# A change to a kernel

A Trainium2 kernel in raw Bass. Each change is traced through the code before it is run; then its result is given, and at the end why.

## The inputs

From the reference program:

~~~python
kernel_name = 'mk_gnn_resnorm_d4_gnn_r32_4737c1'
~~~

The reference program's inputs, by name, type and shape:

~~~text
x: float32 [3125, 128]
src: int32 [103125]
dst: int32 [103125]
edge_attr_3: float32 [103125, 3]
edge_attr_64: float32 [103125, 64]
edge_weight: float32 [103125]
edge_weight1: float32 [103125, 1]
L0_gnn_We1: float32 [64, 128]
L0_gnn_be1: float32 [128]
L0_gnn_We2: float32 [128, 128]
L0_gnn_be2: float32 [128]
L0_gnn_Wt: float32 [1, 128]
L0_gnn_bt: float32 [128]
L0_gnn_Wn1: float32 [256, 128]
L0_gnn_bn1: float32 [128]
L0_gnn_Wn2: float32 [128, 128]
L0_gnn_bn2: float32 [128]
L1_gnn_Wq: float32 [128, 128]
L1_gnn_bq: float32 [128]
L1_gnn_Wk: float32 [128, 128]
L1_gnn_bk: float32 [128]
L1_gnn_Wv: float32 [128, 128]
L1_gnn_bv: float32 [128]
L1_gnn_We1: float32 [128, 1]
L1_gnn_be1: float32 [128]
L1_gnn_We2: float32 [8, 128]
L1_gnn_be2: float32 [8]
L1_gnn_Wo: float32 [128, 128]
L1_gnn_bo: float32 [128]
L1_gnn_ln_g: float32 [128]
L1_gnn_ln_b: float32 [128]
L2_gnn_w_self: float32 [128, 128]
L2_gnn_b_self: float32 [128]
L2_gnn_w_neigh: float32 [128, 128]
L2_gnn_b_neigh: float32 [128]
L3_gnn_W: float32 [128, 128]
L3_gnn_b: float32 [128]
~~~

## The kernel

This version passes the check below. Parts that the changes do not touch are left out, as marked.

~~~python
from contextlib import ExitStack
import numpy as np
import concourse.bass as bass
from concourse import mybir
F32 = mybir.dt.float32
BF16 = mybir.dt.bfloat16
F16 = mybir.dt.float16
I32 = mybir.dt.int32
ALU = mybir.AluOpType
ACT = mybir.ActivationFunctionType
AX = mybir.AxisListType.X
P = 125
K = 15
GK = 3
G = K // GK
C = 128
H = 8
# ... lines 18 to 24 stand in the diff
def bcast(ap, n):
    return ap.unsqueeze(2).to_broadcast([ap.shape[0], ap.shape[1], n])
def rows(ap, a):
    return ap.unsqueeze(1).to_broadcast([ap.shape[0], a, ap.shape[1]])
class Gnn:
    def __init__(self, nc, ins, out):
        self.nc, self.ins, self.out = nc, ins, out
        self.N = ins["x"].shape[0]
        self.E = ins["src"].shape[0]
        self.NB = self.N // P
        self.S = self.E // (P * K)
        assert self.N == P * self.NB and self.E == P * K * self.S
        self.used, self.names = [], {}
# ... lines 38 to 40 left out
    def sbuf(self, name, shape, dt):
        return self.nc.sbuf_tensor(self.unique(name), shape, dt)
    def psum(self, name, shape, dt):
        return self.nc.psum_tensor(self.unique(name), shape, dt)
    def sem(self, ctx, name):
        s = ctx.enter_context(self.nc.semaphore(name))
        self.used.append(s)
        return s
# ... lines 49 to 55 left out
def load_and_lay_out(g, ctx):
    nc, ins, NB, S, N = g.nc, g.ins, g.NB, g.S, g.N
    def sb(name, shape, dt=F32):
        t = ctx.enter_context(g.sbuf(name, shape, dt))
        tensors[name] = t
        return t
# ... lines 62 to 89 left out
    ones = sb("ones", [C, C])
# ... lines 91 to 95 left out
    with ExitStack() as ph:
# ... lines 97 to 102 left out
        block = ph.enter_context(nc.Block())
# ... lines 104 to 109 left out
        def _(pool):
            pool.memset(ident[:], 0.0).then_inc(pool_step, 1)
            pool.memset(ones[:], 1.0).then_inc(pool_step, 1)
# ... lines 113 to 115 left out
            pool.affine_select(out=ident[:], in_=ident[:], compare_op=ALU.not_equal, fill=1.0, base=0,
                               pattern=[[-1, C]], channel_multiplier=1).then_inc(pool_ready, 1)
            pool.affine_select(out=lower[:], in_=lower[:], compare_op=ALU.is_gt, fill=0.0, base=0,
                               pattern=[[-1, P]], channel_multiplier=1).then_inc(pool_ready, 1)
            pool.iota(part_i[:], pattern=[[0, 1]], base=N, channel_multiplier=1).then_inc(pool_ready, 1)
# ... lines 121 to 137 left out
def mark_duplicates(g):
    nc, S, N = g.nc, g.S, g.N
    with ExitStack() as ph:
# ... lines 141 to 145 left out
        for key in ("dst", "src"):
# ... lines 147 to 152 left out
            with block:
# ... lines 154 to 165 left out
                def _(dve):
                    dve.sem_inc(compared, 1)
                    per = 3 * G + 4
                    with dve.Fori(0, S) as s:
# ... lines 170 to 172 left out
                        for i in range(G):
                            dve.wait_ge(rows_ready, s * G + (i + 1))
                            dve.tensor_tensor(same[:], key_ps[:, :, 0:P], bcast(key_slot[:, i * GK:(i + 1) * GK], P),
                                              ALU.is_equal).then_inc(chain, 1)
# ... lines 177 to 193 left out
def node_linear(g, name, src, outs):
# ... lines 195 to 197 left out
    with ExitStack() as ph:
# ... lines 199 to 205 left out
        copied = g.sem(ph, name + "_copied")
        product_ready = g.sem(ph, name + "_product_ready")
        stored = g.sem(ph, name + "_stored")
        block = ph.enter_context(nc.Block())
        @block.scalar
        def _(act):
            with act.Fori(0, NB // B) as i:
                act.wait_ge(turned_ready, i + 1)
                act.copy(stage[:], src[:, bass.ds(i * B, B), :]).then_inc(staged, 1)
        @block.tensor
        def _(pe):
            pe.sem_inc(turned_ready, 1)
            with pe.Fori(0, NB // B) as i:
                pe.wait_ge(staged, i + 1)
                pe.wait_ge(copied, i + 1)
# ... lines 221 to 223 left out
                pe.wait_ge(copied, i + 2)
                pe.wait_ge(stored, i + 1)
# ... lines 226 to 230 left out
        def _(dve):
            dve.sem_inc(copied, 1)
            dve.sem_inc(stored, 1)
            with dve.Fori(0, NB // B) as i:
                dve.wait_ge(turned_ready, i + 2)
                dve.tensor_copy(turned[:], turn_ps[:, 0:B, 0:P]).then_inc(copied, 1)
# ... lines 237 to 240 left out
                ins.then_inc(stored, 1)
# ... lines 242 to 245 left out
        block = ph.enter_context(g.nc.Block())
# ... lines 247 to 251 left out
class Chain:
    def __init__(self, eng, sem):
        self.eng, self.sem, self.n = eng, sem, 0
# ... lines 255 to 267 left out
        block = ph.enter_context(nc.Block())
# ... lines 269 to 290 left out
        block = ph.enter_context(g.nc.Block())
# ... lines 292 to 301 left out
        block = ph.enter_context(nc.Block())
# ... lines 303 to 318 left out
class Scatter:
    def __init__(self, g, ph, key):
        nc = g.nc
        self.g, self.key_f, self.once = g, g.t[key + "_f"], g.t[key + "_once"]
        sb = lambda name, shape, dt=F32: ph.enter_context(g.sbuf(name, shape, dt))
        self.key_slot = sb("key_slot", [P, K])
        self.once_slot = sb("once_slot", [P, K], I32)
        self.same = sb("same", [P, K, P])
        self.msg = sb("msg", [P, K, W])
        self.tile_sums = sb("tile_sums", [P, K, W])
        self.key_ps = ph.enter_context(g.psum("key_ps", [P, GK + 1, 128], F32))
        self.sum_ps = ph.enter_context(g.psum("sum_ps", [P, 512], F32))
        sem = lambda name: g.sem(ph, name)
        self.keys_staged, self.key_rows, self.same_ready = sem("keys_staged"), sem("key_rows"), sem("same_ready")
        self.msg_ready, self.summed, self.sums_out = sem("msg_ready"), sem("summed"), sem("sums_out")
        self.once_staged, self.rows_out, self.tick = sem("once_staged"), sem("rows_out"), sem("tick")
        self.scattered, self.base = g.scattered, g.scattered_so_far
        g.scattered_so_far += 16 * g.S * (K // TABLES)
# ... lines 337 to 340 left out
    def compare(self, dve, s):
        for i in range(G):
            at = slice(i * GK, (i + 1) * GK)
# ... lines 344 to 399 left out
class Gather:
    def __init__(self, g, ph, name, table, key, arrived=0):
        self.table, self.key_i = table, g.t[key + "_i"]
        self.slot = ph.enter_context(g.sbuf(name + "_slot", [P, K], I32))
        self.got = ph.enter_context(g.sbuf(name + "_got", [P, K, C], F32))
        self.staged = g.sem(ph, name + "_staged")
        self.used = g.sem(ph, name + "_used")
        self.tick = g.sem(ph, name + "_tick")
        self.arrived, self.base = g.arrived[arrived], g.arrived_so_far[arrived]
        g.arrived_so_far[arrived] += 16 * GK * g.S
# ... lines 410 to 421 left out
def edges_l0(g):
    nc, S = g.nc, g.S
# ... lines 424 to 427 left out
    with ExitStack() as ph:
        sb = lambda name, shape: ph.enter_context(g.sbuf(name, shape, F32))
        ps = lambda name: ph.enter_context(g.psum(name, [C, 512], F32))
# ... lines 431 to 438 left out
        ea_ps, h1_ps, ts_ps, ef_ps, pre_ps = ps("ea_ps"), ps("h1_ps"), ps("ts_ps"), ps("ef_ps"), ps("pre_ps")
        sem = lambda name: g.sem(ph, name)
# ... lines 441 to 444 left out
        block = ph.enter_context(nc.Block())
# ... lines 446 to 491 left out
        def _(act):
# ... lines 493 to 495 left out
            with act.Fori(0, S) as s:
                for i in range(G):
                    at = slice(i * GK, (i + 1) * GK)
# ... lines 499 to 501 left out
                    act.activation(gateT[:, at, :].rearrange("c k p -> c (k p)"), ts_ps[:, 0:GK * P], ACT.Sigmoid,
                                   bias=t["L0_gnn_bt"][:, 0:1]).then_inc(gate_out, 1)
# ... lines 504 to 507 left out
                for i in range(G):
                    at = slice(i * GK, (i + 1) * GK)
# ... lines 510 to 515 left out
        def _(dve):
# ... lines 517 to 521 left out
            with dve.Fori(0, S) as s:
                sc.stage_keys(dve, s)
                for i in range(G):
                    at = slice(i * GK, (i + 1) * GK)
# ... lines 526 to 531 left out
                for i in range(G):
                    at = slice(i * GK, (i + 1) * GK)
# ... lines 534 to 556 left out
def edges_l1_scores(g):
    nc, S, t = g.nc, g.S, g.t
    len_dram = g.ins["edge_weight1"].rearrange("(s n) o -> s (n o)", n=P * K)
    with ExitStack() as ph:
        sb = lambda name, shape: ph.enter_context(g.sbuf(name, shape, F32))
# ... lines 562 to 568 left out
        sem = lambda name: g.sem(ph, name)
        row_in, spread, hid_out = sem("row_in"), sem("spread"), sem("hid_out")
        bias_ready, chain, scored = sem("bias_ready"), sem("chain"), sem("scored")
        block = ph.enter_context(nc.Block())
# ... lines 573 to 604 left out
        def _(dve):
# ... lines 606 to 609 left out
            with dve.Fori(0, S) as s:
                for i in range(G):
                    at = slice(i * GK, (i + 1) * GK)
# ... lines 613 to 646 left out
    nc, S = g.nc, g.S
    with ExitStack() as ph:
        sb = lambda name: ph.enter_context(g.sbuf(name, [P, S * K], F32))
# ... lines 650 to 653 left out
        block = ph.enter_context(nc.Block())
# ... lines 655 to 683 left out
def head_maximum(g):
    nc = g.nc
    with ExitStack() as ph:
# ... lines 687 to 689 left out
        ps = ph.enter_context(g.psum("max_ps", [P, 2, 512], F32))
        dve_step, pe_step = g.sem(ph, "max_dve"), g.sem(ph, "max_pe")
        block = ph.enter_context(nc.Block())
# ... lines 693 to 703 left out
        def _(pe):
# ... lines 705 to 707 left out
            pe.matmul(ps[:, 1, 0:H], g.t["ones"][0:H, 0:P], diag[:], start=True, stop=True).then_inc(pe_step, 1)
def edges_simple(g, table, key_from, key_to, weighted):
    nc, S, t = g.nc, g.S, g.t
    with ExitStack() as ph:
# ... lines 712 to 716 left out
        block = ph.enter_context(nc.Block())
# ... lines 718 to 731 left out
        def _(dve):
# ... lines 733 to 736 left out
            with dve.Fori(0, S) as s:
# ... lines 738 to 743 left out
                for i in range(G):
                    at = slice(i * GK, (i + 1) * GK)
                    dve.wait_ge(ga.arrived[i], 16 * GK * s + (ga.base + 16 * GK))
# ... lines 747 to 761 left out
        def _(pool):
# ... lines 763 to 773 left out
            for u in range(TABLES):
                pool.wait_ge(sc.scattered[u], sc.base + 16 * S * (K // TABLES))
    g.clear_semaphores()
def on_vector(g, steps):
    with ExitStack() as ph:
        done = g.sem(ph, "step_done")
        block = ph.enter_context(g.nc.Block())
        @block.vector
        def _(dve):
            for n, (who, f) in enumerate(steps):
                if who == "dve":
                    if n:
                        dve.wait_ge(done, n)
                    f(dve).then_inc(done, 1)
            dve.wait_ge(done, len(steps))
        @block.scalar
        def _(act):
            for n, (who, f) in enumerate(steps):
                if who == "act":
                    if n:
                        act.wait_ge(done, n)
                    f(act).then_inc(done, 1)
def attention_out(g, ph, tables):
    nc, NB, t = g.nc, g.NB, g.t
    x = t["x_sb"]
    sb = lambda name, shape: ph.enter_context(g.sbuf(name, shape, F32))
    total = sb("total", [P, NB, W])
    part = [sb(f"part{i}", [P, NB, W]) for i in range(2)]
# ... lines 802 to 812 left out
    layer_norm(g, scr, hid, scale=t["L1_gnn_ln_g"], shift=t["L1_gnn_ln_b"])
# ... lines 814 to 841 left out
def general_gnn(g):
    nc, N, NB, S, t = g.nc, g.N, g.NB, g.S, g.t
    x, count, dinv = t["x_sb"], g.count, g.dinv
    sb = lambda c, name, shape: c.enter_context(g.sbuf(name, shape, F32))
# ... lines 846 to 852 left out
    with ExitStack() as ph:
        total = sb(ph, "total", [P, NB, W])
        part = [sb(ph, f"part{i}", [P, NB, W]) for i in range(2)]
# ... lines 856 to 887 left out
    with ExitStack() as ph:
        total = sb(ph, "total", [P, NB, W])
        part = [sb(ph, f"part{i}", [P, NB, W]) for i in range(2)]
# ... lines 891 to 900 left out
    with ExitStack() as lay:
# ... lines 902 to 911 left out
        part = [sb(lay, f"part{i}", [P, NB, W]) for i in range(2)]
        hid = sb(lay, "hid", [P, NB, C])
        collect_sums(g, total, part, g.sums)
        convolution_out(g, total[:, :, 0:C], h3, hid)
    g.clear_semaphores()
def windows(g, ctx):
    nc, S, ins, t = g.nc, g.S, g.ins, g.t
    L = P * K
    keep = lambda name, shape, dt=F32: ctx.enter_context(g.sbuf(name, shape, dt))
    t["rank_f"] = keep("rank_f", [P, S, K])
    t["cell_f"] = keep("cell_f", [P, S, K])
    t["block_f"] = keep("block_f", [P, S, K])
# ... lines 924 to 930 stand in the diff
    t["be2_3"] = keep("be2_3", [3, GK * H], BF16)
    t["ones_b"] = keep("ones_b", [3, P], BF16)
    t["fast_ok"] = keep("fast_ok", [1, 1], I32)
    dram = lambda name, shape, dt=F32: nc.dram_tensor(name, shape, dt, kind="Internal").ap()
# ... lines 935 to 939 left out
    with ExitStack() as ph:
        sb = lambda name, shape, dt=F32: ph.enter_context(g.sbuf(name, shape, dt))
        raw = sb("raw", [S, L], I32)
# ... lines 943 to 951 left out
        loaded, chain, pool_done = g.sem(ph, "win_loaded"), g.sem(ph, "win_chain"), g.sem(ph, "win_pool")
        ready, stored, back = g.sem(ph, "win_ready"), g.sem(ph, "win_stored"), g.sem(ph, "win_back")
        turned, consts_in = g.sem(ph, "win_turned"), g.sem(ph, "win_consts_in")
        ints = sb("ints", [P, S, K], I32)
        quot, over, hi6 = sb("quot", [P, S, K]), sb("over", [P, S, K]), sb("hi6", [P, S, K])
# ... lines 957 to 963 stand in the diff
            sp.dma_start(raw[:], ins["dst"].rearrange("(s n) -> s n", n=L)).then_inc(loaded, 16)
            sp.dma_start(row["time"][:], ins["edge_weight"].rearrange("(s n) -> s n", n=L)).then_inc(loaded, 16)
            sp.dma_start(row["len"][:], ins["edge_weight1"].rearrange("(s n) o -> s (n o)", n=L)).then_inc(loaded, 16)
            sp.wait_ge(ready, 1)
            sp.dma_start(rank_dram, rank[:]).then_inc(stored, 16)
            sp.dma_start(first_dram, change[:]).then_inc(stored, 16)
            sp.dma_start(g.rank_rows, rank_b[:].rearrange("s k p -> s (k p)")).then_inc(stored, 16)
            sp.wait_ge(stored, 48)
            sp.dma_start(t["rank_f"][:], rank_dram.rearrange("s (p k) -> p s k", k=K)).then_inc(back, 16)
            sp.dma_start(firsts[:], first_dram.rearrange("s (p k) -> p s k", k=K)).then_inc(back, 16)
            sp.wait_ge(ready, 2)
            for j in range(3):
                sp.dma_start(g.time9[:, 3 * j:3 * j + 3, :], parts["time"][:]).then_inc(stored, 16)
                sp.dma_start(g.len9[:, 3 * j:3 * j + 3, :], parts["len"][:]).then_inc(stored, 16)
                sp.dma_start(wt9_dram[:, j, :].unsqueeze(0), wparts["Wt_row"][:]).then_inc(stored, 16)
                sp.dma_start(we9_dram[:, j, :].unsqueeze(0), wparts["We1_row"][:]).then_inc(stored, 16)
            sp.dma_start(be3_dram.unsqueeze(0), bparts[:]).then_inc(stored, 16)
            sp.wait_ge(stored, 48 + 13 * 16)
# ... lines 982 to 984 left out
                sp.dma_start(t["be2_3"][:, k * H:(k + 1) * H], be3_dram).then_inc(consts_in, 16)
            sp.wait_ge(consts_in, (2 + GK) * 16)
# ... lines 987 to 993 stand in the diff
            pe.transpose(flag_ps[0:1, 0:S], bad[:], t["ident"][0:S, 0:S]).then_inc(turned, 1)
        @block.vector
        def _(dve):
# ... lines 997 to 1006 left out
            link(dve.tensor_scalar(worse[:], rank[:, L - 1:L], float(R) - 0.5, None, ALU.is_gt))
# ... lines 1008 to 1010 left out
            dve.tensor_copy(rank_b[:], rank[:].rearrange("s (p k) -> s k p", k=K)).then_inc(ready, 1)
# ... lines 1012 to 1027 left out
            dve.sem_inc(ready, 1)
            dve.wait_ge(pool_done, 1)
            link(dve.tensor_copy(t["iota_h"][:], iota_i[:]))
# ... lines 1031 to 1039 left out
            link(dve.tensor_tensor(t["block_f"][:], quot[:], hi6[:], ALU.subtract))
# ... lines 1041 to 1043 left out
            link(dve.scalar_tensor_tensor(out=t["cell_f"][:], in0=over[:], scalar=float(R), in1=t["rank_f"][:],
                                          op0=ALU.mult, op1=ALU.add))
# ... lines 1046 to 1063 left out
def wait_count(eng, sem, n):
    if not isinstance(n, int) or n > 0:
        eng.wait_ge(sem, n)
def slots(eng, S, slot, ahead, apart=2):
# ... lines 1068 to 1075 left out
    for i in range(G):
        slot(S - 1, i)
def on(stage, s, i, lag, S):
# ... lines 1079 to 1084 stand in the diff
    D = ea_dram.shape[3]
    table = g.fast_sums[0][0]
    with ExitStack() as ph:
        sb = lambda name, shape, dt=F32: ph.enter_context(g.sbuf(name, shape, dt))
        ps = lambda name: ph.enter_context(g.psum(name, [C, 512], F32))
        sem = lambda name: g.sem(ph, name)
# ... lines 1091 to 1093 left out
        xa, xa_slot = sb("xa_got", [P, K, C]), sb("xa_slot", [P, K], I32)
        msg = sb("msg", [P, K, C])
        ones_f, ones_b = sb("onehot_f", [P, K, R]), sb("onehot_b", [P, K, R], BF16)
        sumT = sb("sumT", [C, R])
        found = sb("found", [R, 4])
        spare = sb("spare", [R, 1])
# ... lines 1100 to 1106 stand in the diff
        h1_ready, h1_out, ef_ready, ef_out = sem("h1_ready"), sem("h1_out"), sem("ef_ready"), sem("ef_out")
        pre_ready, added, msg_ready = sem("pre_ready"), sem("added"), sem("msg_ready")
        onehot, summed, sumT_out, row_ready = sem("onehot"), sem("summed"), sem("sumT_out"), sem("row_ready")
        found_out, chain, slot_ready, row_out = sem("found_out"), sem("chain"), sem("slot_ready"), sem("row_out")
# ... lines 1111 to 1116 left out
        block = ph.enter_context(nc.Block())
# ... lines 1118 to 1120 left out
        def _(sp):
            def clear(tab, done):
                sp.dma_start(tab.rearrange("(p j) c -> p (j c)", p=P), t["zeros"][:, 0:26 * tab.shape[1]])\
                    .then_inc(done, 16)
            def load(s, i, n):
                wait_count(sp, ea_turned, n - G + 1)
                sp.dma_start(ea[:, grp(i), :], ea_dram[bass.ds(s, 1), :, grp(i), :].rearrange("o p k c -> p (o k) c"))\
                    .then_inc(ea_in[i], 16)
                wait_count(sp, ts_spread, n - G + 1)
                at = slice(i * GK * P, (i + 1) * GK * P)
# ... lines 1131 to 1142 stand in the diff
                pe.wait_ge(ea_in[i], 16 * s + 16)
                wait_count(pe, eaT_out, n)
                pe.sem_inc(tick, 1)
# ... lines 1146 to 1163 left out
            def before_relu(s, i, n):
                pe.wait_ge(ef_out, n + 1)
                wait_count(pe, added, n)
                for k in range(GK):
                    ins = pe.matmul(pre_ps[0:P, k * C:(k + 1) * C], efT[:, i * GK + k, :], t["Wn1_edge"][:],
                                    start=True, stop=True)
                ins.then_inc(pre_ready, 1)
            def add_up(s, i, n):
                pe.wait_ge(onehot, n + 1)
                pe.wait_ge(msg_ready, n + 1)
                if i == 0:
                    wait_count(pe, sumT_out, s)
# ... lines 1176 to 1188 stand in the diff
                on(turn, s, i, 4, S)
# ... lines 1190 to 1198 stand in the diff
        def _(act):
            def turned_out(s, i, n):
                act.wait_ge(ea_turned, n + 1)
                act.copy(flat(eaT, i), ea_ps[0:D, 0:GK * P]).then_inc(eaT_out, 1)
            def gate(s, i, n):
                act.wait_ge(ts_spread, n + 1)
                wait_count(act, ef_out, n - G + 1)
                act.activation(flat(gateT, i), ts_ps[:, 0:GK * P], ACT.Sigmoid, bias=t["L0_gnn_bt"][:, 0:1])\
                    .then_inc(gate_out, 1)
            def hidden(s, i, n):
                act.wait_ge(h1_ready, n + 1)
                act.activation(flat(h1T, i), h1_ps[:, 0:GK * P], ACT.Relu, bias=t["L0_gnn_be1"][:, 0:1])\
                    .then_inc(h1_out, 1)
            def message(s, i, n):
                act.wait_ge(added, n + 1)
                wait_count(act, summed, n - G + 1)
                act.activation(msg[:, grp(i), :], xa[:, grp(i), :], ACT.Relu).then_inc(msg_ready, 1)
            def sums_out(s, i, n):
                act.wait_ge(summed, s * G + G)
                wait_count(act, row_ready, s)
                act.copy(sumT[:], sum_ps[:, 0:R]).then_inc(sumT_out, 1)
            def rows_out(s, i, n):
                act.wait_ge(row_ready, s + 1)
                wait_count(act, scattered, s_base + 16 * s)
                act.copy(out_rows[:, 0:C], row_ps[0:R, 0:C]).then_inc(row_out, 1)
# ... lines 1224 to 1229 stand in the diff
                if i == 2:
                    on(rows_out, s, i, -G, S)
                on(message, s, i, 1, S)
# ... lines 1233 to 1243 stand in the diff
                dve.wait_ge(chain, c + 1)
                dve.scalar_tensor_tensor(out=spare[:], in0=spare[:], scalar=t["trash"][0:R, 0:1], in1=found[:, 0:1],
                                         op0=ALU.mult, op1=ALU.add).then_inc(chain, 1)
                dve.wait_ge(chain, c + 2)
                dve.tensor_tensor(spare[:], spare[:], found[:, 1:2], ALU.add).then_inc(chain, 1)
                dve.wait_ge(chain, c + 3)
                wait_count(dve, scattered, s_base + 16 * s)
                dve.tensor_copy(out_rows[:, C:C + 1], found[:, 3:4])
                dve.tensor_copy(t["node_i"][:, bass.ds(s, 1)], spare[:]).then_inc(chain, 1)
                dve.wait_ge(chain, c + 4)
                dve.tensor_copy(node_slot[:], spare[:]).then_inc(slot_ready, 1)
            def ranks(s, i, n):
                wait_count(dve, summed, n - G + 1)
                rank = t["rank_f"][:, bass.ds(s, 1), grp(i)].rearrange("p o k -> p (o k)")
                dve.tensor_tensor(ones_f[:, grp(i), :], rows(t["iota_r"][:], GK), bcast(rank, R), ALU.is_equal)
                dve.tensor_tensor(ones_b[:, grp(i), :], rows(t["iota_r"][:], GK), bcast(rank, R), ALU.is_equal)\
# ... lines 1260 to 1266 left out
            def add_node(s, i, n):
                dve.wait_ge(pre_ready, n + 1)
                dve.wait_ge(arrived[i], 16 * GK * s + (a_base + 16 * GK))
                dve.tensor_tensor(flat(xa, i), pre_ps[0:P, 0:GK * C], flat(xa, i), ALU.add).then_inc(added, 1)
            def stage(s, i, n):
# ... lines 1272 to 1281 stand in the diff
            slots(dve, S, slot, G)
            nodes_out(S - 1, 0, 0)
        @block.gpsimd
        def _(pool):
# ... lines 1286 to 1293 left out
            def scatter(s, i, n):
                pool.wait_ge(slot_ready, s + 1)
                pool.wait_ge(row_out, s + 1)
# ... lines 1297 to 1309 left out
class Expand:
    def __init__(self, g, ph, table):
        nc, self.g, self.table = g.nc, g, table
        sb = lambda name, shape, dt=F32: ph.enter_context(g.sbuf(name, shape, dt))
        self.rank_row, self.onehotT = sb("rank_row", [R, K * P], BF16), sb("onehotT", [R, K, P], BF16)
        self.got, self.slot = sb("rows_got", [R, 3 * C], BF16), sb("rows_slot", [R, 1], I32)
        self.now = sb("rows_now", [R, 3 * C], BF16)
        self.ps = [ph.enter_context(g.psum(f"spread_ps{b}", [P, 512], F32)) for b in range(2)]
        sem = lambda name: g.sem(ph, name)
        self.row_in = [sem(f"rank_in{i}") for i in range(G)]
        self.ready, self.spread, self.used = sem("onehotT_ready"), sem("rows_spread"), sem("rows_used")
        self.staged, self.tick, self.copied = sem("rows_staged"), sem("rows_tick"), sem("rows_copied")
        self.arrived, self.base = g.arrived[1][0], g.window_arrived
        g.window_arrived += 16 * g.S
    def load(self, sp, s, i, n):
        wait_count(sp, self.ready, n - G + 1)
        at = slice(i * GK * P, (i + 1) * GK * P)
        sp.dma_start(self.rank_row[:, at], self.g.rank_rows[bass.ds(s, 1), at].rearrange("o n -> (o n)").partition_broadcast(R))\
            .then_inc(self.row_in[i], 16)
    def onehot(self, dve, s, i, n):
        dve.wait_ge(self.row_in[i], 16 * s + 16)
        wait_count(dve, self.spread, n - G + 1)
        dve.tensor_scalar(self.onehotT[:, i * GK:(i + 1) * GK, :].rearrange("r k p -> r (k p)"),
                          self.rank_row[:, i * GK * P:(i + 1) * GK * P], self.g.t["part_f"][0:R, 0:1], None, ALU.is_equal)\
            .then_inc(self.ready, 1)
    def stage(self, dve, s, i, n):
        wait_count(dve, self.arrived, self.base + 16 * s if not isinstance(s, int) or s > 0 else 0)
        dve.tensor_copy(self.slot[:], self.g.t["node_i"][:, bass.ds(s, 1)]).then_inc(self.staged, 1)
    def gather(self, pool, s, i, n):
        pool.wait_ge(self.staged, s + 1)
        wait_count(pool, self.copied, s)
# ... lines 1341 to 1343 left out
    def copy(self, act, s, i, n):
        act.wait_ge(self.arrived, 16 * s + (self.base + 16))
        wait_count(act, self.spread, s * G)
        act.copy(self.now[:], self.got[:]).then_inc(self.copied, 1)
    def product(self, pe, s, i, n):
        if i == 0:
            pe.wait_ge(self.copied, s + 1)
        pe.wait_ge(self.ready, n + 1)
        wait_count(pe, self.used, n if i == 0 else n - 1)
        for k in range(GK):
            for j in range(3):
# ... lines 1355 to 1422 stand in the diff
        len_ps = ph.enter_context(g.psum("len_ps", [C, 512], F32))
        bias_ps = [ph.enter_context(g.psum(f"bias_ps{b}", [P, GK, H], F32)) for b in range(2)]
# ... lines 1425 to 1428 left out
        block = ph.enter_context(nc.Block())
        grp = lambda i: slice(i * GK, (i + 1) * GK)
        @block.sync
        def _(sp):
            def load(s, i, n):
                wait_count(sp, spread, n - G + 1)
                at = slice(i * GK * P, (i + 1) * GK * P)
                sp.dma_start(row[:, at], g.len9[bass.ds(s, 1), :, at].rearrange("o j n -> (o j) n")).then_inc(row_in[i], 16)
                ex.load(sp, s, i, n)
# ... lines 1438 to 1443 left out
            sp.wait_ge(ct.stored, 16 * S)
        @block.tensor
        def _(pe):
# ... lines 1447 to 1456 left out
            def bias(s, i, n, k):
# ... lines 1458 to 1470 left out
        def _(act):
            def hidden(s, i, n):
                act.wait_ge(spread, n + 1)
                wait_count(act, bias_ready, n - G + 1)
                act.activation(hidT[:, grp(i), :].rearrange("c k p -> c (k p)"), len_ps[:, 0:GK * P],
                               ACT.Silu, bias=t["L1_gnn_be1"][:, 0:1]).then_inc(hid_out, 1)
# ... lines 1477 to 1486 left out
        def _(dve):
            def score(s, i, n):
                dve.wait_ge(ex.spread, n + 1)
                dve.wait_ge(arrived[i], 16 * GK * s + (a_base + 16 * GK))
                dve.tensor_tensor(prod[:], q[:, grp(i), :],
                                  ex.ps[i % 2][:, 0:GK * C].rearrange("p (k c) -> p k c", k=GK), ALU.mult)\
                    .then_inc(ex.used, 1)
            def reduce(s, i, n):
                dve.wait_ge(ex.used, n + 1)
# ... lines 1496 to 1503 left out
            def cut_off(s, i, n):
                dve.wait_ge(scored, n + 1)
                dve.tensor_tensor(g.scores[:, bass.ds(s * K + i * GK, GK), :], dots[:, grp(i), :],
                                  bcast(g.cut[:, bass.ds(s * K + i * GK, GK)], H), ALU.mult).then_inc(cut_done, 1)
# ... lines 1508 to 1523 left out
        def _(pool):
            def gather(s, i, n):
                pool.wait_ge(staged, n + 1)
                wait_count(pool, ex.used, n - G + 1)
# ... lines 1528 to 1532 left out
            def slot(s, i):
                on(gather, s, i, 0, S)
                if i == G - 2:
                    on(lambda *a: ex.gather(pool, *a), s, i, G, S)
            ex.gather(pool, 0, 0, 0)
            slots(pool, S, slot, 0)
    g.clear_semaphores()
def fast_l1_messages(g):
    nc, S, t = g.nc, g.S, g.t
    tables = g.fast_sums[1]
    T = len(tables)
    assert T == GK
    BEYOND = 8192.0
    assert g.N + P < BEYOND
# ... lines 1547 to 1553 stand in the diff
        msg, tile_sums = sb("msg", [P, K, W]), sb("tile_sums", [P, K, W])
        key_ps = ph.enter_context(g.psum("key_ps", [P, GK + 1, 128], F32))
        sum_ps = [ph.enter_context(g.psum(f"sum_ps{b}", [P, 512], F32)) for b in range(2)]
        exp_in, exp_out, staged, key_rows = sem("exp_in"), sem("exp_out"), sem("staged"), sem("key_rows")
        compared, counted, spare_out, once_ready = sem("compared"), sem("counted"), sem("spare_out"), sem("once_ready")
        summed, sums_out, tick = sem("summed"), sem("sums_out"), sem("pool_tick")
# ... lines 1560 to 1562 left out
        block = ph.enter_context(nc.Block())
# ... lines 1564 to 1569 left out
        def _(sp):
# ... lines 1571 to 1576 left out
            sp.wait_ge(ct.stored, 16 * S)
        @block.tensor
        def _(pe):
# ... lines 1580 to 1587 left out
            def tile_products(s, i, n):
                pe.wait_ge(compared, n + 1)
                pe.wait_ge(ex.used, n + 1)
# ... lines 1591 to 1594 left out
                ins.then_inc(summed, 1)
# ... lines 1596 to 1602 left out
        def _(act):
            def weights(s, i, n):
                act.wait_ge(exp_in, n + 1)
                wait_count(act, summed, n - G + 1)
                act.activation(msg[:, grp(i), C:W], below[:, grp(i), :], ACT.Exp).then_inc(exp_out, 1)
            def sums_of(s, i, n):
                act.wait_ge(summed, n + 1)
# ... lines 1610 to 1623 left out
        def _(dve):
# ... lines 1625 to 1629 left out
            def compare(s, i, n):
                dve.wait_ge(key_rows, n + 1)
                wait_count(dve, summed, n - G + 1)
                dve.tensor_tensor(same[:, grp(i), :], key_ps[:, 0:GK, 0:P], bcast(key_slot[:, grp(i)], P),
                                  ALU.is_equal).then_inc(compared, 1)
# ... lines 1635 to 1654 left out
            def weigh(s, i, n):
                dve.wait_ge(ex.spread, n + 1)
                dve.wait_ge(exp_out, n + 1)
                wait_count(dve, summed, n - G + 1)
                dve.tensor_tensor(
                    msg[:, grp(i), 0:C].rearrange("p k (h d) -> p k h d", h=H),
                    ex.ps[i % 2][:, 0:GK * C].rearrange("p (k h d) -> p k h d", k=GK, h=H),
                    msg[:, grp(i), C:W].unsqueeze(3).to_broadcast([P, GK, H, C // H]), ALU.mult).then_inc(ex.used, 1)
# ... lines 1663 to 1706 left out
def fast_sum_neighbours(g, x3, weight, tables):
    nc, S, NB, t = g.nc, g.S, g.NB, g.t
    WB = 5
    CB = 5
# ... lines 1711 to 1713 left out
    with ExitStack() as ph:
        sb = lambda name, shape, dt=F32: ph.enter_context(g.sbuf(name, shape, dt))
        sem = lambda name: g.sem(ph, name)
        counts = sb("counts_in", [P, WB, NB * R], F16)
        aggT, out_rows, slot = sb("aggT", [C, WB * R]), sb("agg_rows", [R, WB, C]), sb("agg_slot", [R, WB], I32)
        agg_ps = [ph.enter_context(g.psum(f"agg_ps{b}", [C, 512], F32)) for b in range(1)]
        row_ps = ph.enter_context(g.psum("agg_row_ps", [R, 2, 512], F32))
        loaded = [sem(f"counts_loaded{c}") for c in range(chunks)]
        used, agg_out, row_ready, row_out = sem("counts_used"), sem("agg_out"), sem("agg_row_ready"), sem("agg_row_out")
# ... lines 1723 to 1727 left out
        block = ph.enter_context(nc.Block())
# ... lines 1729 to 1732 left out
        def _(sp):
            def body(s, before, last):
                for c in range(chunks):
                    if before:
                        sp.wait_ge(used, (s - 1) * chunks + (c + 1))
                    at = slice(c * CB * R, (c + 1) * CB * R)
# ... lines 1739 to 1742 left out
        def _(pe):
            def body(s, before, last):
# ... lines 1745 to 1753 left out
                pe.wait_ge(row_out, s + 1)
# ... lines 1755 to 1760 left out
        def _(dve):
            def body(s, before, last):
                if before:
                    sent(dve, s)
                dve.tensor_copy(slot[:], t["node_i"][:, bass.ds(s * WB, WB)]).then_inc(staged, 1)
                dve.wait_ge(used, s * chunks + chunks)
                dve.tensor_copy(aggT[:], agg_ps[0][:, 0:WB * R]).then_inc(agg_out, 1)
# ... lines 1768 to 1770 left out
        def _(act):
            def body(s, before, last):
# ... lines 1773 to 1775 left out
                act.copy(out_rows[:], row_ps[:].rearrange("r b (w c) -> r (b w) c", c=C)[:, 0:WB, :]).then_inc(row_out, 1)
            act.sem_inc(row_out, 1)
            edge_loop(act, steps, body, 1)
        @block.gpsimd
        def _(pool):
            def body(s, before, last):
                pool.wait_ge(staged, s + 1)
                pool.wait_ge(row_out, s + 2)
# ... lines 1784 to 1799 left out
        block = ph.enter_context(g.nc.Block())
# ... lines 1801 to 1815 left out
def fast_gnn(g):
    nc, N, NB, S, t = g.nc, g.N, g.NB, g.S, g.t
    x, count, dinv = t["x_sb"], g.count, g.dinv
    sb = lambda c, name, shape, dt=F32: c.enter_context(g.sbuf(name, shape, dt))
    with ExitStack() as ph:
        xa = sb(ph, "xa_sb", [P, NB, C])
        node_linear(g, "xa", x, [(t["Wn1_node"], t["L0_gnn_bn1"], xa)])
# ... lines 1823 to 1828 stand in the diff
        collect_sums(g, total, None, g.fast_sums[0])
        on_vector(g, [
            ("dve", lambda e: e.tensor_copy(count[:], total[:, :, C:C + 1].rearrange("p j o -> p (j o)"))),
# ... lines 1832 to 1837 left out
    with ExitStack() as lay:
        g.scores = sb(lay, "scores", [P, S * K, H])
        g.top = sb(lay, "top", [P, H])
        with ExitStack() as ph:
            qkv = [sb(ph, n, [P, NB, C]) for n in ("q_sb", "k_sb", "v_sb")]
            left = sb(ph, "left", [P, NB, C])
            k3, v3 = sb(ph, "k3", [P, NB, 3, C], BF16), sb(ph, "v3", [P, NB, 3, C], BF16)
            node_linear(g, "qkv", x, [(t[f"L1_gnn_W{n}_T"], t[f"L1_gnn_b{n}"], o) for n, o in zip("qkv", qkv)])
            for f, parts in ((qkv[1], k3), (qkv[2], v3)):
                split_features(g, f[:], [parts[:, :, j, :] for j in range(3)] + [left[:]])
            spare = t["zeros"][:].bitcast(BF16)[:, 0:3 * C].unsqueeze(1)
            to_table(g, [(g.q, qkv[0]), (g.k3[0:N, :], k3[:].rearrange("p j a c -> p j (a c)")),
                         (g.v3[0:N, :], v3[:].rearrange("p j a c -> p j (a c)")),
                         (g.k3[N:N + P, :], spare), (g.v3[N:N + P, :], spare)])
        with ExitStack() as ph:
            g.cut = sb(ph, "cut", [P, S * K])
            cutoff(g)
# ... lines 1855 to 1861 stand in the diff
        attention_out(g, ph, g.fast_sums[1])
    with ExitStack() as ph:
        x3, left = sb(ph, "x3", [P, NB, 3, C], BF16), sb(ph, "left", [P, NB, C])
# ... lines 1865 to 1867 left out
    with ExitStack() as ph:
        total, scr = sb(ph, "total", [P, NB, C]), sb(ph, "scr", [P, NB, C])
        part, per = sb(ph, "part", [P, NB, C]), sb(ph, "per", [P, NB])
        collect_sums(g, total, [part], g.fast_sums[2])
        degrees(g, per)
        on_vector(g, [
# ... lines 1874 to 1880 left out
    with ExitStack() as lay:
# ... lines 1882 to 1891 left out
        total, part = sb(lay, "total", [P, NB, C]), sb(lay, "part", [P, NB, C])
        collect_sums(g, total, [part], g.fast_sums[3])
        convolution_out(g, total[:], self_loop, part)
def gnn(nc, ins, out):
    g = Gnn(nc, ins, out)
    N, NB, S = g.N, g.NB, g.S
    table = lambda name, n, w, dt=F32: nc.dram_tensor(name, (n, w), dt, kind="Internal").ap()
    g.xa, g.q, g.k, g.v = (table(n + "_table", N, C) for n in ("xa", "q", "k", "v"))
    g.k3, g.v3 = table("k3_table", N + P, 3 * C, BF16), table("v3_table", N + P, 3 * C, BF16)
# ... lines 1901 to 1904 left out
    g.counts = nc.dram_tensor("counts_dram", (S, P, NB * R), F16, kind="Internal").ap()
    with ExitStack() as ctx:
        g.scattered = [ctx.enter_context(nc.semaphore(f"scattered{u}")) for u in range(TABLES)]
        g.arrived = [[ctx.enter_context(nc.semaphore(f"arrived{w}{i}")) for i in range(G)] for w in range(2)]
# ... lines 1909 to 1946 left out
~~~

## The check

Each version is built for the chip and then run in the instruction-level simulator with its race detector on. The run must end, and the outputs must be finite and agree with the reference within bounds. A version can fail by a data race, a semaphore race, a deadlock, NaN or inf, wrong values, a read of memory that it has not written, or a refusal by the build. The simulator fills memory that was never written with NaN and refuses most reads of bytes that still belong to an earlier tile.

## Change 1, to the kernel above

~~~diff
--- before.py
+++ after.py
@@ -18,7 +18,7 @@
 W = C + H
 TABLES = 5
 R = 64
-HALF = (13, 12)
+PARTS = (4, 8, 13)
 FLAG_STEP = 9
 LN_EPS = 1e-5
 CUTOFF = 5.0
@@ -924,7 +924,7 @@
     t["first4"] = keep("first4", [P, S * K, 4], BF16)
     t["node_i"] = keep("node_i", [R, S + 1], I32)
     t["iota_r"] = keep("iota_r", [P, R])
-    t["iota_h"] = keep("iota_h", [P, HALF[0] * R], F16)
+    t["iota_h"] = keep("iota_h", [P, max(PARTS) * R], F16)
     t["part_f"] = keep("part_f", [P, 1])
     t["Wt9"] = keep("Wt9", [9, C], BF16)
     t["We1_9"] = keep("We1_9", [9, C], BF16)
@@ -957,7 +957,7 @@
         firsts = sb("firsts", [P, S, K])
         flag_ps = ph.enter_context(g.psum("flag_ps", [1, 512], F32))
         flag_f = sb("flag_f", [1, 1])
-        iota_i = sb("iota_i", [P, HALF[0] * R], I32)
+        iota_i = sb("iota_i", [P, max(PARTS) * R], I32)
         block = ph.enter_context(nc.Block())
         @block.sync
         def _(sp):
@@ -987,7 +987,7 @@
             sp.wait_ge(back, 2 * 16)
         @block.gpsimd
         def _(pool):
-            pool.iota(iota_i[:], pattern=[[1, HALF[0] * R]], base=0, channel_multiplier=0).then_inc(pool_done, 1)
+            pool.iota(iota_i[:], pattern=[[1, max(PARTS) * R]], base=0, channel_multiplier=0).then_inc(pool_done, 1)
         @block.tensor
         def _(pe):
             pe.wait_ge(chain, FLAG_STEP)
@@ -1079,6 +1079,70 @@
     j = i + lag
     if there(s + j // G, S):
         stage(s + j // G, j % G, s * G + j)
+class Counts:
+    def __init__(self, g, ph, part):
+        self.g, self.part, self.n = g, part, PARTS[part] * R
+        self.banks = -(-self.n // 512)
+        sb = lambda name, shape, dt=F16: ph.enter_context(g.sbuf(name, shape, dt))
+        self.block, self.cell = sb("block_ones", [P, K, P]), sb("cell_ones", [P, K, self.n])
+        self.squares = sb("block_squares", [P, GK, P])
+        self.out = sb("counts", [P, self.n])
+        self.ps = ph.enter_context(g.psum("counts_ps", [P, self.banks, 512], F32))
+        sem = lambda name: g.sem(ph, name)
+        self.ready, self.blocks = sem("cells_ready"), sem("blocks_ready")
+        self.squared = sem("blocks_squared")
+        self.summed, self.copied, self.stored = sem("cells_summed"), sem("counts_out"), sem("counts_stored")
+    def blocks_of(self, act, s, i, n):
+        wait_count(act, self.blocks, n)
+        for k in range(GK):
+            ins = act.activation(self.squares[:, k, :], self.g.t["iota_h"][:, 0:P], ACT.Square, scale=-1.0,
+                                 bias=self.g.t["block_f"][:, bass.ds(s, 1), i * GK + k:i * GK + k + 1]
+                                 .rearrange("p o k -> p (o k)"))
+        ins.then_inc(self.squared, 1)
+        act.wait_ge(self.squared, n + 1)
+        wait_count(act, self.summed, n - G + 1)
+        act.activation(self.block[:, i * GK:(i + 1) * GK, :], self.squares[:], ACT.Relu, scale=-1.0,
+                       bias=self.g.t["ones"][0:P, 0:1]).then_inc(self.blocks, 1)
+    def blocks_on_vector(self, dve, s, i, n):
+        wait_count(dve, self.summed, n - G + 1)
+        for k in range(i * GK, (i + 1) * GK):
+            ins = dve.tensor_scalar(self.block[:, k, :], self.g.t["iota_h"][:, 0:P],
+                                    self.g.t["block_f"][:, bass.ds(s, 1), k:k + 1].rearrange("p o k -> p (o k)"),
+                                    None, ALU.is_equal)
+        ins.then_inc(self.blocks, 1)
+    def cells_of(self, dve, s, i, n):
+        t = self.g.t
+        wait_count(dve, self.summed, n - G + 1)
+        for k in range(i * GK, (i + 1) * GK):
+            ins = dve.tensor_scalar(self.cell[:, k, :], t["iota_h"][:, 0:self.n],
+                                    t["cell_f"][:, bass.ds(s, 1), k:k + 1].rearrange("p o k -> p (o k)"),
+                                    None, ALU.is_equal)
+        ins.then_inc(self.ready, 1)
+    def products(self, pe, s, i, n, tiles=range(GK)):
+        m = self.n // self.banks
+        if tiles[0] == 0:
+            pe.wait_ge(self.ready, n + 1)
+            pe.wait_ge(self.blocks, n + 1)
+            if i == 0:
+                wait_count(pe, self.copied, s)
+        for k in (i * GK + tile for tile in tiles):
+            for b in range(self.banks):
+                ins = pe.matmul(self.ps[:, b, 0:m], self.block[:, k, :], self.cell[:, k, b * m:(b + 1) * m],
+                                start=(k == 0), stop=(k == K - 1))
+        if tiles[-1] == GK - 1:
+            ins.then_inc(self.summed, 1)
+    def copy_out(self, act, s, i, n):
+        act.wait_ge(self.summed, s * G + G)
+        wait_count(act, self.stored, 16 * s)
+        act.copy(self.out[:].rearrange("p (b m) -> p b m", b=self.banks), self.ps[:, :, 0:self.n // self.banks]).then_inc(self.copied, 1)
+    def store(self, sp, s, i, n):
+        at = R * sum(PARTS[:self.part])
+        sp.wait_ge(self.copied, s + 1)
+        sp.dma_start(self.g.counts[bass.ds(s, 1), :, at:at + self.n].rearrange("o p n -> (o p) n"), self.out[:])\
+            .then_inc(self.stored, 16)
+def shift_cells(g, part):
+    on_vector(g, [("dve", lambda e: e.tensor_scalar(g.t["cell_f"][:], g.t["cell_f"][:], -float(PARTS[part] * R), None,
+                                                    ALU.add))])
 def fast_l0(g):
     nc, S, t = g.nc, g.S, g.t
     ea_dram = g.ins["edge_attr_64"].rearrange("(s p k) c -> s p k c", p=P, k=K)
@@ -1100,7 +1164,9 @@
         node_slot = sb("node_slot", [R, 1], I32)
         out_rows = sb("out_rows", [R, W])
         ea_ps, h1_ps, ts_ps, ef_ps = ps("ea_ps"), ps("h1_ps"), ps("ts_ps"), ps("ef_ps")
-        pre_ps, sum_ps, row_ps, found_ps = ps("pre_ps"), ps("sum_ps"), ps("row_ps"), ps("found_ps")
+        pre_ps, sum_ps, row_ps = ps("pre_ps"), ps("sum_ps"), ps("row_ps")
+        found_ps = row_ps[0:R, C:C + 4]
+        ct = Counts(g, ph, 0)
         ea_in, ts_in = [sem(f"ea_in{i}") for i in range(G)], [sem(f"ts_in{i}") for i in range(G)]
         ea_turned, eaT_out = sem("ea_turned"), sem("eaT_out")
         ts_spread, gate_out = sem("ts_spread"), sem("gate_out")
@@ -1131,12 +1197,17 @@
                 sp.dma_start(ts[:, at], g.time9[bass.ds(s, 1), :, at].rearrange("o j n -> (o j) n")).then_inc(ts_in[i], 16)
             def slot(s, i):
                 on(load, s, i, 0, S)
+                if i == 3:
+                    on(lambda *a: ct.store(sp, *a), s, i, -2 * G, S)
             clear(table, cleared)
             slots(sp, S, slot, 0)
+            ct.store(sp, S - 2, 0, 0)
+            ct.store(sp, S - 1, 0, 0)
             later = [tab for tables in g.fast_sums[1:] for tab in tables]
             for tab in later:
                 clear(tab, cleared_later)
             sp.wait_ge(cleared_later, 16 * len(later))
+            sp.wait_ge(ct.stored, 16 * S)
         @block.tensor
         def _(pe):
             def turn(s, i, n):
@@ -1176,13 +1247,14 @@
                     wait_count(pe, found_out, s)
                 for k in range(i * GK, (i + 1) * GK):
                     pe.matmul(sum_ps[:, 0:R], msg[:, k, :], ones_f[:, k, :], start=(k == 0), stop=(k == K - 1))
-                    ins = pe.matmul(found_ps[0:R, 0:4], ones_b[:, k, :],
+                    ins = pe.matmul(found_ps, ones_b[:, k, :],
                                     t["first4"][:, bass.ds(s * K + k, 1), :].rearrange("p o j -> p (o j)"),
                                     start=(k == 0), stop=(k == K - 1))
                 ins.then_inc(summed, 1)
             def rows_through(s, i, n):
                 pe.wait_ge(sumT_out, s + 1)
                 wait_count(pe, row_out, s)
+                pe.wait_ge(found_out, s + 1)
                 pe.matmul(row_ps[0:R, 0:C], sumT[:], t["L0_gnn_Wn2"][:], start=True, stop=True).then_inc(row_ready, 1)
             def slot(s, i):
                 on(first, s, i, 3, S)
@@ -1190,9 +1262,10 @@
                 on(second, s, i, 2, S)
                 on(spread, s, i, 3, S)
                 on(before_relu, s, i, 1, S)
-                if i == 1:
+                if i == 0:
                     on(rows_through, s, i, -G, S)
                 on(add_up, s, i, 0, S)
+                on(lambda *a: ct.products(pe, *a), s, i, 0, S)
             slots(pe, S, slot, 4)
             rows_through(S - 1, 0, 0)
         @block.scalar
@@ -1224,6 +1297,7 @@
             def slot(s, i):
                 if i == 0:
                     on(sums_out, s, i, -G, S)
+                    on(lambda *a: ct.copy_out(act, *a), s, i, -G, S)
                 on(hidden, s, i, 3, S)
                 on(turned_out, s, i, 4, S)
                 on(gate, s, i, 3, S)
@@ -1233,11 +1307,12 @@
             slots(act, S, slot, 4)
             sums_out(S - 1, 0, 0)
             rows_out(S - 1, 0, 0)
+            ct.copy_out(act, S - 1, 0, 0)
         @block.vector
         def _(dve):
             def nodes_out(s, i, n):
                 dve.wait_ge(summed, s * G + G)
-                dve.tensor_copy(found[:], found_ps[0:R, 0:4]).then_inc(found_out, 1)
+                dve.tensor_copy(found[:], found_ps).then_inc(found_out, 1)
                 dve.wait_ge(found_out, s + 1)
                 c = s * 4
                 dve.tensor_scalar(spare[:], found[:, 2:3], -1.0, 1.0, ALU.mult, ALU.add).then_inc(chain, 1)
@@ -1272,10 +1347,12 @@
                 dve.tensor_copy(xa_slot[:, grp(i)], t["src_i"][:, bass.ds(s, 1), grp(i)]
                                 .rearrange("p o k -> p (o k)")).then_inc(staged, 1)
             def slot(s, i):
+                if i == 0:
+                    on(nodes_out, s, i, -G, S)
                 on(ranks, s, i, 2, S)
                 on(features, s, i, 2, S)
-                if i == 0:
-                    on(nodes_out, s, i, -G, S)
+                on(lambda *a: ct.blocks_on_vector(dve, *a), s, i, 1, S)
+                on(lambda *a: ct.cells_of(dve, *a), s, i, 1, S)
                 on(stage, s, i, G, S)
                 on(add_node, s, i, 1, S)
             dve.memset(out_rows[:], 0.0)
@@ -1355,68 +1432,12 @@
                 ins = pe.matmul(self.ps[i % 2][:, k * C:(k + 1) * C], self.onehotT[:, i * GK + k, :],
                                 self.now[:, j * C:(j + 1) * C], start=(j == 0), stop=(j == 2))
         ins.then_inc(self.spread, 1)
-class Counts:
-    def __init__(self, g, ph, half):
-        self.g, self.half, self.n = g, half, HALF[half] * R
-        sb = lambda name, shape, dt=F16: ph.enter_context(g.sbuf(name, shape, dt))
-        self.block, self.cell = sb("block_ones", [P, K, P]), sb("cell_ones", [P, K, self.n])
-        self.squares = sb("block_squares", [P, GK, P])
-        self.out = sb("counts", [P, self.n])
-        self.ps = ph.enter_context(g.psum("counts_ps", [P, 2, 512], F32))
-        sem = lambda name: g.sem(ph, name)
-        self.ready, self.blocks = sem("cells_ready"), sem("blocks_ready")
-        self.squared = sem("blocks_squared")
-        self.summed, self.copied, self.stored = sem("cells_summed"), sem("counts_out"), sem("counts_stored")
-    def blocks_of(self, act, s, i, n):
-        wait_count(act, self.blocks, n)
-        for k in range(GK):
-            ins = act.activation(self.squares[:, k, :], self.g.t["iota_h"][:, 0:P], ACT.Square, scale=-1.0,
-                                 bias=self.g.t["block_f"][:, bass.ds(s, 1), i * GK + k:i * GK + k + 1]
-                                 .rearrange("p o k -> p (o k)"))
-        ins.then_inc(self.squared, 1)
-        act.wait_ge(self.squared, n + 1)
-        wait_count(act, self.summed, n - G + 1)
-        act.activation(self.block[:, i * GK:(i + 1) * GK, :], self.squares[:], ACT.Relu, scale=-1.0,
-                       bias=self.g.t["ones"][0:P, 0:1]).then_inc(self.blocks, 1)
-    def cells_of(self, dve, s, i, n):
-        t = self.g.t
-        wait_count(dve, self.summed, n - G + 1)
-        for k in range(i * GK, (i + 1) * GK):
-            ins = dve.tensor_scalar(self.cell[:, k, :], t["iota_h"][:, 0:self.n],
-                                    t["cell_f"][:, bass.ds(s, 1), k:k + 1].rearrange("p o k -> p (o k)"),
-                                    None, ALU.is_equal)
-        ins.then_inc(self.ready, 1)
-    def products(self, pe, s, i, n, tiles=range(GK)):
-        m = self.n // 2
-        if tiles[0] == 0:
-            pe.wait_ge(self.ready, n + 1)
-            pe.wait_ge(self.blocks, n + 1)
-            if i == 0:
-                wait_count(pe, self.copied, s)
-        for k in (i * GK + tile for tile in tiles):
-            for b in range(2):
-                ins = pe.matmul(self.ps[:, b, 0:m], self.block[:, k, :], self.cell[:, k, b * m:(b + 1) * m],
-                                start=(k == 0), stop=(k == K - 1))
-        if tiles[-1] == GK - 1:
-            ins.then_inc(self.summed, 1)
-    def copy_out(self, act, s, i, n):
-        act.wait_ge(self.summed, s * G + G)
-        wait_count(act, self.stored, 16 * s)
-        act.copy(self.out[:].rearrange("p (b m) -> p b m", b=2), self.ps[:, :, 0:self.n // 2]).then_inc(self.copied, 1)
-    def store(self, sp, s, i, n):
-        at = R * HALF[0] * self.half
-        sp.wait_ge(self.copied, s + 1)
-        sp.dma_start(self.g.counts[bass.ds(s, 1), :, at:at + self.n].rearrange("o p n -> (o p) n"), self.out[:])\
-            .then_inc(self.stored, 16)
-def shift_cells(g):
-    on_vector(g, [("dve", lambda e: e.tensor_scalar(g.t["cell_f"][:], g.t["cell_f"][:], -float(HALF[0] * R), None,
-                                                    ALU.add))])
 def fast_l1_scores(g):
     nc, S, t = g.nc, g.S, g.t
     with ExitStack() as ph:
         sb = lambda name, shape, dt=F32: ph.enter_context(g.sbuf(name, shape, dt))
         sem = lambda name: g.sem(ph, name)
-        ex, ct = Expand(g, ph, g.k3), Counts(g, ph, 0)
+        ex, ct = Expand(g, ph, g.k3), Counts(g, ph, 1)
         q, q_slot = sb("q_got", [P, K, C]), sb("q_slot", [P, K], I32)
         row, hidT, dots = sb("len_row", [9, K * P], BF16), sb("hidT", [C, K, P]), sb("dots", [P, K, H])
         prod = sb("prod", [P, GK, C])
@@ -1547,7 +1568,7 @@
     with ExitStack() as ph:
         sb = lambda name, shape, dt=F32: ph.enter_context(g.sbuf(name, shape, dt))
         sem = lambda name: g.sem(ph, name)
-        ex, ct = Expand(g, ph, g.v3), Counts(g, ph, 1)
+        ex, ct = Expand(g, ph, g.v3), Counts(g, ph, 2)
         below = sb("below", [P, K, H])
         key_slot, late, once = sb("key_slot", [P, K]), sb("late", [P, K]), sb("once", [P, K], I32)
         same, junk, spare = sb("same", [P, K, P]), sb("junk", [P, K, P]), sb("spare_row", [P, K])
@@ -1823,6 +1844,7 @@
         to_table(g, [(g.xa, xa)])
     g.clear_semaphores()
     fast_l0(g)
+    shift_cells(g, 0)
     with ExitStack() as ph:
         total = sb(ph, "total", [P, NB, W])
         scr, hid = sb(ph, "scr", [P, NB, C]), sb(ph, "hid", [P, NB, C])
@@ -1855,7 +1877,7 @@
             g.clear_semaphores()
             fast_l1_scores(g)
         head_maximum(g)
-        shift_cells(g)
+        shift_cells(g, 1)
         g.clear_semaphores()
         fast_l1_messages(g)
     with ExitStack() as ph:
~~~

### Trace

1. Hunks in order.
- `PARTS = (4, 8, 13)` replaces `HALF`. `iota_h`, `iota_i` and the Pool iota are sized by `max(PARTS) * R`.
- `Counts` moves up. It gains `banks`, `blocks_on_vector`, a general `m`, a new store offset, and `shift_cells(g, part)`.
- `fast_l0`: `found_ps` becomes `row_ps[0:R, C:C + 4]`, and `ct = Counts(g, ph, 0)` is added.
- SP gains stores. PE gains a `found_out` wait, moves `rows_through` from slot 1 to slot 0, and gains `ct.products`. ACT gains `copy_out`. DVE moves `nodes_out` first and gains blocks and cells.
- `fast_l1_scores` takes part 1 and `fast_l1_messages` takes part 2. `fast_gnn` shifts cells twice.

2. Sizes. 4+8+13 = 25 = 13+12, so the parts cover the same `NB * R` columns as before. Widths are 256, 512 and 832; `banks` = 1, 1, 2; m = 256, 512, 416. Each matmul output is at most 512 fp32, which is one bank. Store offsets are 0, 256 and 768. Shifts are 256 after part 0 and 512 after part 1, 768 in total, which match. The iota reaches 831, exact in fp16, and has the same size as before.

3. PSUM in `fast_l0`: ea, h1, ts, ef, pre, sum and row take 7 banks, and counts takes 1, giving 8 of 8. It fits only because `found_ps` lost its own bank. In scores `counts_ps` shrinks to one bank. In messages the list is ex 2, counts 2, key 1, sum 2 = 7, unchanged.

4. SBUF in `fast_l0` grows by 15·125·2 = 3750, 15·256·2 = 7680, 750 and 512 bytes, 12692 per partition. The total cannot be formed from the printed lines. Messages grows by 15·64·2 + 128 = 2048 bytes.

5. Vector operands. `blocks_on_vector` compares an fp16 iota with an fp32 `[P, 1]` pointer scalar, in the form of `cells_of`. The Trainium skill (VectorE page) allows such a scalar at its own dtype. The result is 1 where iota equals `block_f`, which is what Relu(1 − d²) gave. `iota_h`, `block_f` and `cell_f` are filled in `windows`. `squares` and `squared` stay unused in this phase; nobody reads or waits on them.

6. Counts handshakes. PE products(s,0) needs `copied` ≥ s, from copy_out(s−1) in ACT slot (s,0). That copy needs `summed` ≥ 5s, from products(s−1,4) in the previous PE slot. It also needs `stored` ≥ 16(s−1), whose last store is store(s−2). On SP, slot (s,3) with lag −10 gives j = −7, so step s−2: `store` waits `copied` ≥ s−1, met in ACT slot (s−1,0). Loads up to (s,3) need only turn and spread of (s−1,3), issued in PE slots (s−2,4) and (s−1,0). No cycle appears. At the end, SP stores S−2 and S−1, ACT copies S−1 once `stored` ≥ 16(S−1), and SP waits 16·S. The counts close. The bodies of `slots` and `there` are left out in part; their peeling for a lag of −2G cannot be checked.

7. Reuse of cells and blocks: (s,i) waits `summed` ≥ n−4, so products of (s−1,i) are complete. Those were issued in an earlier PE slot than the consumer at lag 1. This closes.

8. Moved `nodes_out`. DVE slot (s,0) now first waits `summed` ≥ 5s and scatter(s−2). That scatter needs row_out(s−2) from ACT slot (s−1,2), which needs `row_ready` from PE slot (s−1,0). PE rows_through(s−1) waits `found_out` ≥ s, incremented by the first instruction of nodes_out(s−1), before any scatter wait. The one-hots for PE slot (s,0) were made in DVE slot (s−1,3). There is no deadlock in the printed lines.

9. Shared bank, accumulation bits. Does `rows_through` with `start=True` break the found group? The PSUM page of the Trainium skill says a first matmul clears bits over the whole bank in its quadrants. The call now sits in slot 0 before add_up(s,0), between found(s−1), which is finished and read, and found(s), which starts with its own clear. The row result needs no later accumulation. The values hold; slot 1 would have broken them, and the move cures that.

10. Shared bank, simultaneous access. Readers are DVE `tensor_copy(found[:], found_ps)` and ACT `act.copy(out_rows[:, 0:C], row_ps[0:R, 0:C])`. Writers are both PE matmuls. PE rows_through(s−1) against the DVE read is closed by `pe.wait_ge(found_out, s + 1)`. DVE against ACT: nodes_out(s) follows summed(s,4), which needs message(s,4), issued in ACT slot (s,3) after rows_out(s−1) in slot (s,2). This closes too.

11. PE found(s) against ACT rows_out(s−1). In PE slot (s,0), `rows_through` increments `row_ready` to s, then add_up(s,0) writes `found_ps` in the same bank and in partitions 0–63. Its waits are `onehot` ≥ n+1, `msg_ready` ≥ n+1, `sumT_out` ≥ s and `found_out` ≥ s. None is `row_out` ≥ s. The `row_out` wait inside rows_through(s−1) has value s−1, the previous read.

12. Could `msg_ready` order it by transit? ACT issues message at lag 1, so messages (s,0), (s,1) and (s,2) are issued in slots (s−1,4), (s,0) and (s,1). All precede rows_out(s−1) in slot (s,2); only message(s,3) follows it. So add_up of (s,0), (s,1) and (s,2) may run before, during or after the ACT read. With s=1: PE at n=5, 6, 7 writes found while ACT waits `row_ready` ≥ 1 and reads row(0). Nothing orders the two.

13. Does something hold ACT's read after those matmuls instead? ACT waits `row_ready` and `scattered`. Messages and hidden before it need PE `first` or DVE `added`; the slot-(s,1) `hidden` needs PE `first` of slot (s,1), issued before add_up(s,1). So add_up(s,1) and add_up(s,2) remain free against the read. Columns 0–127 and 128–131 are disjoint bytes, but the PSUM page says PE write against ScalarE read in one bank and quadrant collides, disjoint columns included. Before the change found had its own bank, so this pair is new.

14. Extra `on_vector` call: a single step, with `done` reaching 1. Other `on_vector` calls also run after phases with no visible clear, and how semaphores are recycled lies in left-out lines, so no fault can be asserted.

15. Weighing: sizes, shifts, accumulation bits and handshakes hold. The one fault shown is the unordered ACT read of `row_ps` beside the PE found matmuls in the same bank and quadrants. It recurs each window, though the clash may depend on timing if only a simultaneous access counts. The forecast is a PSUM bank conflict; the doubt is whether disjoint columns are caught.

Verdict before the run: it fails with a data race (chance of passing: 40 in 100).

### Result

The version failed with a data race.

~~~text
PsumBankConflict: PSUM bank conflict (core 0): Activation READ(row_ps) and the earlier PE WRITE(row_ps) both use PSUM bank 6, partitions 0-31, and nothing orders them: the earlier instruction is PE instruction #223 and engine Activation is only synchronized with PE instructions through #214.
Prior Instruction I-1009 :  PE Matmult out=[dt.float32@row_ps_set+128:[[512, 64], [1, 4]]] in=[dt.bfloat16@first4_set+92:[[3300, 125], [1, 4]], dt.bfloat16@onehot_b_set+512:[[960, 125], [1, 64]]] start_tensor_calc=False stop_tensor_calc=False tile_size=(128, 64) tile_position=(0, 0)  update:S[summed]++1
Current Instruction I-1633 : ACT TensorCopy wait:S[row_ready]>=1 out=[dt.float32@out_rows_set:[[136, 64], [1, 128]]] in=[dt.float32@row_ps_set:[[512, 64], [1, 128]]]  update:S[row_out]++1
~~~

## Trying a fix

Steps 10 to 13 found this. PE instruction #223 is the `found_ps` matmul and updates `summed`; Activation, synchronized through #214, reads `row_ps` in bank 6. `add_up` needs a `row_out` wait, and `rows_out` must leave ACT slot 2, or `hidden` deadlocks against that wait.

~~~diff
--- before.py
+++ after.py
@@ -1246,4 +1246,5 @@
                     wait_count(pe, sumT_out, s)
                     wait_count(pe, found_out, s)
+                    wait_count(pe, row_out, s)
                 for k in range(i * GK, (i + 1) * GK):
                     pe.matmul(sum_ps[:, 0:R], msg[:, k, :], ones_f[:, k, :], start=(k == 0), stop=(k == K - 1))
@@ -1299,9 +1300,8 @@
                     on(sums_out, s, i, -G, S)
                     on(lambda *a: ct.copy_out(act, *a), s, i, -G, S)
+                    on(rows_out, s, i, -G, S)
                 on(hidden, s, i, 3, S)
                 on(turned_out, s, i, 4, S)
                 on(gate, s, i, 3, S)
-                if i == 2:
-                    on(rows_out, s, i, -G, S)
                 on(message, s, i, 1, S)
             slots(act, S, slot, 4)
~~~

`add_up(s,0)` now follows the read of row s-1, so PE and ACT no longer meet in that bank. ACT slot (s,0) waits for `rows_through(s-1)`, whose inputs come from earlier slots, `sums_out` and the first DVE copy, so no cycle appears. The new risk is the earlier `scattered` wait: the place of the Pool scatter is not printed, though DVE already waits for it in its slot 0. SBUF space and store peeling remain untested. Chance of passing: 82 in 100.

The patched version passed the check.

The run confirms that the wait and the earlier `rows_out` pass the check together; neither was run alone, nor was the patched version run on a chip. It cures the fault and keeps the change whole. Given up is the overlap of the found matmuls with ACT's row read, and ACT now waits for the row before `hidden` of slot (s,0). The wait could also end `rows_through`. The deadlock named in the cause was not run. SBUF space was not untested, as the try said: the first run was built and reached the simulator, so its tensors had fitted, and the patch adds none.

## Why change 1 failed

The rule is in the message and the skill's PSUM page: a PE write and a ScalarE read of one bank and quadrant collide, disjoint columns included. Before the change `found_ps` had its own bank, and `rows_through` waited on `row_out` before overwriting the row. The found matmuls had no need of that wait until they shared the bank. A chip would be harmed when the two overlap in time.

The trace in hindsight. Step 11 decided it, naming the missing `row_out` wait.

Step 12 is false in "only message(s,3) follows it": message(s,4), issued in slot (s,3), follows too, as step 10 uses. It is also false that "add_up of (s,0), (s,1) and (s,2) may run before, during or after", and step 13 in "add_up(s,1) and add_up(s,2) remain free". For s=1, `hidden`, `turned_out` and `gate` of slot (1,2) stand before `rows_out` and wait for PE work issued after `add_up(1,1)`. That leaves `add_up(1,2)` free, and the message's write is its last found product: first4 offset 92 = 4·23, and 23 = 15 + 8.

The doubt over disjoint columns in step 15 is settled. Steps 6 and 14 rested partly on left-out lines.

To carry over. When a PSUM result moves into spare columns of another tensor's bank, check every access to either part against every other engine's access to the same bank and quadrants, reads against reads included, and confirm that each such pair is ordered, one way or the other.
